# A change to a kernel

A Trainium2 kernel in Tile. Each change is traced through the code before it is run; then its result is given, and at the end why.

## The inputs

The reference program's inputs, by name, type and shape:

~~~text
L0_attn_x: float32 [2, 1024, 512]
L0_attn_Wq: float32 [512, 512]
L0_attn_bq: float32 [512]
L0_attn_Wk: float32 [128, 512]
L0_attn_bk: float32 [128]
L0_attn_Wv: float32 [128, 512]
L0_attn_bv: float32 [128]
L0_attn_Wo: float32 [512, 512]
L0_attn_bo: float32 [512]
L0_ffn_gate_w: float32 [1408, 512]
L0_ffn_up_w: float32 [1408, 512]
L0_ffn_down_w: float32 [512, 1408]
L0_ffn_gate_s: float32 [1408]
L0_ffn_up_s: float32 [1408]
L0_ffn_down_s: float32 [512]
~~~

## The kernel

This version passes the check below.

~~~python
import math
import concourse.bass as bass
import concourse.tile as tile
from concourse import mybir
from concourse.masks import make_identity
F32 = mybir.dt.float32
I32 = mybir.dt.int32
F32R = mybir.dt.float32r
AF = mybir.ActivationFunctionType
ALU = mybir.AluOpType
AX = mybir.AxisListType
PSUM = bass.MemoryType.PSUM
DRAM = bass.MemoryType.DRAM
P = 128
B, T, D = 2, 1024, 512
HQ, HKV, HD = 32, 8, 16
G = HQ // HKV
E = 32
INTER = 1408
NT = T // P
NC = D // P
NF = INTER // P
W = D + 2 * HKV * HD
QK = D + HKV * HD
KV = D + HKV * HD
HALF = 512
NH = T // HALF
TH = HALF // P
SCALE = 1.0 / math.sqrt(HD)
EPS = 1e-5
UNITS = [(b, qh, g) for b in range(B) for qh in range(NH) for g in range(HKV)]
US = NT
STEPS = len(UNITS) * US
QS = HKV * US
RING = 5
PIECES = 3 * NF
LOW = 0xFFF
LEAD = 12
def attn_ffn_kernel(tc, x, wqkv, bqkv, wo, bo, rope, wg, wu, wd, gs, us, ds, out):
    nc = tc.nc
    def pool(name, bufs=1, **kw):
        return tc.alloc_tile_pool(name=name, bufs=bufs, **kw)
    base = pool("base")
    dram = pool("dram", space=DRAM)
    dram2 = pool("dram2", 2, space=DRAM)
    ap1 = pool("ap1")
    ap2 = pool("ap2", 2)
    ap4 = pool("ap4", 4)
    ap3 = pool("ap3", 3)
    wp = pool("wp", RING, side="right")
    qp1 = pool("qp1", side="right")
    qp2 = pool("qp2", 2, side="right")
    qp4 = pool("qp4", 4, side="right")
    sp4 = pool("sp4", 4, side="right")
    ps_q = pool("ps_q", 4, space=PSUM)
    ps_a0 = pool("ps_a0", 4, space=PSUM)
    psf = [(ps_q, "pf")]
    def bank(name, shape=(P, HALF)):
        p, tag = psf[0]
        return p.tile(list(shape), F32, tag=tag, name=name)
    ident = base.tile([P, P], F32, name="ident")
    make_identity(nc, ident)
    wqkv_sb = qp1.tile([P, NC, W], F32, name="wqkv_sb")
    bcol = qp1.tile([P, QK // P], F32, name="bcol")
    bv_sb = qp1.tile([P, W - KV], F32, name="bv_sb")
    rope_sb = qp1.tile([P, NT, 2, HD], F32, name="rope_sb")
    XS = {}
    def load_x(b, t):
        if b == 0:
            if t % TH == 0:
                XS["first"] = ap3.tile([P, TH, D], F32, tag="prob", name="xs0")
            XS[b, t] = XS["first"][:, t % TH, :]
        else:
            XS[b, t] = qp4.tile([P, D], F32, tag="xs", name="xs")
        nc.sync.dma_start(out=XS[b, t], in_=x[b, t * P : (t + 1) * P, :])
    def load_wqkv(n0, n1):
        nc.sync.dma_start(out=wqkv_sb[:, :, n0:n1], in_=wqkv[:, :, n0:n1])
    nc.sync.dma_start(out=rope_sb, in_=rope)
    for t in range(TH):
        load_x(0, t)
    for t in range(TH, NT):
        load_x(0, t)
    load_wqkv(D, KV)
    nc.sync.dma_start(out=bcol, in_=bqkv[:, 0:QK].rearrange("o (m p) -> p (o m)", p=P))
    load_wqkv(0, P)
    load_wqkv(KV, W)
    nc.sync.dma_start(out=bv_sb, in_=bqkv[:, KV:W].to_broadcast([P, W - KV]))
    load_wqkv(P, D)
    wo_sb = base.tile([P, NC, D], F32, name="wo_sb")
    bo_sb = base.tile([P, D], F32, name="bo_sb")
    dsb = base.tile([P, D], F32, name="dsb")
    gst = base.tile([P, NF], F32, name="gst")
    ust = base.tile([P, NF], F32, name="ust")
    gs2 = base.tile([P, NF], F32, name="gs2")
    mhalf = base.tile([P, 1], F32, name="mhalf")
    nc.gpsimd.memset(mhalf, -0.5)
    def load_weights():
        nc.sync.dma_start(out=wo_sb, in_=wo)
        nc.sync.dma_start(out=bo_sb, in_=bo.to_broadcast([P, D]))
        nc.sync.dma_start(out=dsb, in_=ds.to_broadcast([P, D]))
        nc.sync.dma_start(out=gst, in_=gs)
        nc.sync.dma_start(out=ust, in_=us)
        nc.gpsimd.tensor_scalar(gs2, gst, 0.5, None, ALU.mult)
    qT, kT = [], []
    for b in range(B):
        qT_b = dram.tile([NH, 2, 2 * D, HALF], F32, name=f"qT{b}")
        kT_b = dram.tile([2 * HKV * HD, T], F32, name=f"kT{b}")
        qT.append(qT_b)
        kT.append(kT_b)
    x1d = dram.tile([B * T, D], F32, name="x1d")
    vas, mts = [], []
    for b in range(B):
        va = ap1.tile([P, NT, HKV, HD, 2], F32, name=f"va{b}")
        nc.gpsimd.memset(va, 1.0)
        vas.append(va)
    ones = ap1.tile([P, P], F32R, name="ones")
    nc.gpsimd.memset(ones.bitcast(F32), 1.0)
    for i in range(2):
        mt = ap1.tile([P, HALF], F32R, name=f"mt{i}")
        nc.gpsimd.memset(mt.bitcast(F32), 0.0)
        mts.append(mt)
    wsd = dram.tile([PIECES, P, D], F32, name="wsd")
    low = ap1.tile([P, D], I32, name="low")
    flag = base.tile([1, 1], I32, name="flag")
    nc.gpsimd.memset(low, 0)
    SW, SR = {}, {}
    def piece_load(i):
        if i >= PIECES:
            return
        SW[i] = sp4.tile([P, D], F32, tag="sw", name="sw")
        if i < 2 * NF:
            f, up = divmod(i, 2)
            nc.sync.dma_start(
                out=SW[i].rearrange("p (c n) -> p c n", n=P),
                in_=(wu if up else wg)[:, :, f * P : (f + 1) * P],
            )
        else:
            nc.sync.dma_start(out=SW[i], in_=wd[:, i - 2 * NF, :])
    def piece_round(i):
        w = SW.pop(i)
        SR[i] = sp4.tile([P, D], F32R, tag="sr", name="sr")
        nc.scalar.copy(SR[i], w)
        nc.vector.scalar_tensor_tensor(
            low, w.bitcast(I32), LOW, low, ALU.bitwise_and, ALU.bitwise_or
        )
    def piece_store(i):
        nc.sync.dma_start(out=wsd[i], in_=SR.pop(i).bitcast(F32))
    def low_flag():
        red = ap1.tile([P, 1], I32, name="red")
        fl = dram.tile([P, 1], I32, name="fl")
        flr = ap1.tile([1, P], I32, name="flr")
        nc.vector.tensor_reduce(red, low, AX.X, ALU.max)
        nc.sync.dma_start(out=fl, in_=red)
        nc.sync.dma_start(out=flr, in_=fl.rearrange("p o -> o p"))
        after(4, lambda: nc.vector.tensor_reduce(flag, flr, AX.X, ALU.max))
    later = {}
    early = {}
    now = [0]
    def after(n, f):
        later.setdefault(now[0] + n, []).append(f)
    XT, QB = {}, {}
    swap = [(i ^ (HD // 2)) for i in range(E)]
    cosT = qp1.tile([P, T], F32, name="cosT")
    sinT = qp1.tile([P, T], F32, name="sinT")
    def rope_turn():
        rep = qp1.tile([P, NT * 2, P // HD, HD], F32, name="rep")
        nc.vector.tensor_copy(
            rep,
            rope_sb.rearrange("p t s d -> p (t s) d")
            .unsqueeze(2)
            .to_broadcast([P, NT * 2, P // HD, HD]),
        )
        for i, tab in enumerate((cosT, sinT)):
            for half in range(NH):
                pt = bank("pt")
                for t in range(TH):
                    row = rep[:, (half * TH + t) * 2 + i, :, :]
                    nc.tensor.transpose(
                        pt[:, t * P : (t + 1) * P],
                        row.rearrange("p h d -> p (h d)"),
                        ident,
                    )
                nc.scalar.copy(tab[:, half * HALF : (half + 1) * HALF], pt)
    def x_turn(b, t):
        half = t // TH
        if t % TH == 0:
            XT[b, half] = qp2.tile([P, NC, HALF], F32, tag="xT", name="xT")
        xs = XS.pop((b, t))
        pt = bank("pt", (P, NC, P))
        for c in range(NC):
            nc.tensor.transpose(pt[:, c, :], xs[:, c * P : (c + 1) * P], ident)
        to = XT[b, half][:, :, (t % TH) * P : (t % TH + 1) * P]
        if b == 0 and t % 2:
            nc.vector.tensor_copy(to, pt)
        else:
            nc.scalar.copy(to, pt)
    def qk_block(b, half, m, c0=0, c1=NC, fast=False):
        if c0 == 0:
            QB["p"] = bank("pq")
        pq = QB["p"]
        for c in range(c0, c1):
            nc.tensor.matmul(
                pq,
                wqkv_sb[:, c, m * P : (m + 1) * P],
                XT[b, half][:, c, :],
                start=c == 0,
                stop=c == NC - 1,
            )
        if c1 < NC:
            return
        ns = slice(half * HALF, (half + 1) * HALF)
        q = qp2.tile([P, HALF], F32, tag="q", name="q")
        rot = qp1.tile([P, HALF], F32, tag="rot", name="rot")
        t1 = qp1.tile([P, HALF], F32, tag="t1", name="t1")
        hi = qp2.tile([P, HALF], F32R, tag="hi", name="hi")
        lo = qp2.tile([P, HALF], F32R, tag="lo", name="lo")
        nc.scalar.activation(q, pq, AF.Identity, bias=bcol[:, m : m + 1])
        e = nc.vector if fast else nc.gpsimd
        nc.gpsimd.tensor_tensor(t1, q, cosT[:, ns], ALU.mult)
        def rest():
            nc.vector.stream_shuffle(rot, q, swap)
            e.tensor_tensor(rot, rot, sinT[:, ns], ALU.mult)
            e.tensor_tensor(t1, t1, rot, ALU.add)
            (nc.scalar.copy if fast else nc.gpsimd.tensor_copy)(hi, t1)
            e.tensor_tensor(lo, t1, hi.bitcast(F32), ALU.subtract)
        def store():
            for i, h in enumerate((hi, lo)):
                if m == D // P:
                    nc.sync.dma_start(
                        out=kT[b].rearrange("(p r) n -> p r n", r=2)[:, i, ns], in_=h.bitcast(F32)
                    )
                else:
                    nc.sync.dma_start(
                        out=qT[b][half, i, m * 2 * P : (m + 1) * 2 * P, :].rearrange(
                            "(p r) n -> p r n", r=2
                        ),
                        in_=h.bitcast(F32).unsqueeze(1).to_broadcast([P, 2, HALF]),
                    )
        if fast:
            rest()
            store()
        else:
            after(1, rest)
            after(3, store)
    def v_block(b, half):
        pv = bank("pv", (P, TH, HKV * HD))
        for t in range(TH):
            for c in range(NC):
                nc.tensor.matmul(
                    pv[:, t, :],
                    XT[b, half][:, c, t * P : (t + 1) * P],
                    wqkv_sb[:, c, KV:W],
                    start=c == 0,
                    stop=c == NC - 1,
                )
        nc.vector.tensor_tensor(
            vas[b][:, half * TH : (half + 1) * TH, :, :, 0],
            pv.rearrange("p t (g d) -> p t g d", d=HD),
            bv_sb.rearrange("p (g d) -> p g d", d=HD).unsqueeze(1).to_broadcast([P, TH, HKV, HD]),
            ALU.add,
        )
    KS, QH, QL, MX = {}, {}, {}, {}
    def prep(u):
        b, qh, g = UNITS[u]
        KS[u] = ap3.tile([P, T], F32R, tag="KS", name="KS")
        QH[u] = ap3.tile([P, HALF], F32R, tag="QH", name="QH")
        QL[u] = ap3.tile([P, HALF], F32R, tag="QL", name="QL")
        for j in range(G):
            nc.sync.dma_start(
                out=KS[u][j * E : (j + 1) * E, :].bitcast(F32), in_=kT[b][g * E : (g + 1) * E, :]
            )
        for i, op in enumerate((QH[u], QL[u])):
            nc.sync.dma_start(out=op.bitcast(F32), in_=qT[b][qh, i, g * P : (g + 1) * P, :])
    PA, PB = {}, {}
    def max_pass(n, j, i):
        u, s = divmod(n, US)
        t, half = divmod(s, NH)
        if u not in MX:
            MX[u] = ap2.tile([P, TH, G, NH], F32, tag="mx", name="mx")
        r = slice(j * E, (j + 1) * E)
        if i == 0:
            PA[n, j] = ps_a[0].tile([P, HALF], F32, tag="pa", name="pa")
        nc.tensor.matmul(
            PA[n, j],
            (QH, QL)[i][u][r, t * P : (t + 1) * P],
            KS[u][r, half * HALF : (half + 1) * HALF],
            start=i == 0,
            stop=i == 1,
        )
        if i == 1:
            nc.vector.tensor_reduce(MX[u][:, t, j, half : half + 1], PA.pop((n, j)), AX.X, ALU.max)
    def max_rows(u):
        neg = ap2.tile([P, TH, G], F32, tag="neg", name="neg")
        nc.vector.tensor_reduce(neg, MX.pop(u), AX.X, ALU.max, negate=True)
        mm = ap2.tile([P, G, 2, TH], F32R, tag="mm", name="mm")
        hi, lo = (mm[:, :, i, :].rearrange("p j t -> p t j") for i in range(2))
        nc.vector.tensor_copy(hi, neg)
        nc.vector.tensor_tensor(lo, neg, hi.bitcast(F32), ALU.subtract)
        mr = ap2.tile([P, E], F32, tag="mr", name="mr")
        nc.vector.transpose(mr, mm.bitcast(F32).rearrange("p j i t -> p (j i t)"))
        md = dram2.tile([E, P], F32, tag="md", name="md")
        for k in range(P // E):
            nc.sync.dma_start(out=md[:, k * E : (k + 1) * E], in_=mr[k * E : (k + 1) * E, :])
        rows = md.rearrange("(j i t) n -> i j (t n)", j=G, i=2)
        for i in range(2):
            nc.sync.dma_start(out=mts[u % 2][i : P : E, :].bitcast(F32), in_=rows[i])
    def exp_pass(n, j, i, prob, alone=False):
        u, kc = divmod(n, US)
        r = slice(j * E, (j + 1) * E)
        if i == 0:
            pa = alone and (j == G - 1) != (n % 2)
            PB[n, j] = (ps_a[0] if pa else ps_b).tile(
                [P, HALF], F32, tag="pa" if pa else "pb", name="pb"
            )
        nc.tensor.matmul(
            PB[n, j],
            ones[r, :] if i == 2 else KS[u][r, kc * P : (kc + 1) * P],
            (QH[u], QL[u], mts[u % 2])[i][r, :],
            start=i == 0,
            stop=i == 2,
        )
        if i == 2:
            nc.scalar.activation(prob[:, j, :], PB.pop((n, j)), AF.Exp, scale=SCALE)
    PV, PVN, NUM = {}, {}, {}
    def av(n, prob):
        u, kc = divmod(n, US)
        b, qh, g = UNITS[u]
        done = PVN[u] = PVN.get(u, -1) + 1
        if done == 0:
            PV[u] = ps_v.tile([P, HALF], F32, tag="pv", name="pv")
        for j in range(G):
            nc.tensor.matmul(
                PV[u][j * E : (j + 1) * E, :],
                vas[b][:, kc, g, :, :].rearrange("p d o -> p (d o)"),
                prob[:, j, :],
                start=done == 0,
                stop=done == US - 1,
            )
        if done == US - 1:
            unit_out(u)
    def unit_out(u):
        b, qh, g = UNITS[u]
        q = u // HKV
        o = ap1.tile([P, HALF], F32, tag="o", name="o")
        nc.scalar.copy(o, PV.pop(u))
        if g % 2 == 0:
            NUM[q, g // 2] = ap4.tile([P, HALF], F32, tag="num", name="num")
            NUM["den"] = ap1.tile([P, HALF], F32, tag="den", name="den")
        num, den = NUM[q, g // 2], NUM["den"]
        r0 = (g % 2) * G * HD
        rows = slice(r0, r0 + G * HD)
        nc.sync.dma_start(out=num[rows, :], in_=o[0:P:2, :])
        nc.sync.dma_start(out=den[rows, :], in_=o[1:P:2, :])
        if g % 2:
            c = now[0] // 2
            for k in range(TH):
                ns = slice(k * P, (k + 1) * P)
                f = lambda ns=ns: nc.vector.reciprocal(den[:, ns], den[:, ns])
                if g == HKV - 1:
                    after(k // 2 + 1, f)
                else:
                    early.setdefault(c + 2 + k // 2, []).append(f)
            f = lambda: nc.vector.tensor_tensor(num, num, den, ALU.mult)
            if g == HKV - 1:
                after(3, f)
            else:
                early.setdefault(c + 4, []).append(f)
    XQ, FP = {}, {}
    DONE = set()
    LASTQ = B * NH - 1
    def load_residual(q, t):
        b, qh = divmod(q, NH)
        XQ[q, t] = fp5.tile([P, D], F32, tag="xq", name="xq")
        r = qh * TH + t
        nc.sync.dma_start(out=XQ[q, t], in_=x[b, r * P : (r + 1) * P, :])
        nc.gpsimd.tensor_tensor(XQ[q, t], XQ[q, t], bo_sb, ALU.add)
    WT, ASKED = {}, [0]
    def ask_weights(n):
        while ASKED[0] <= min(n, B * NH * 2 * NF - 1):
            i = ASKED[0]
            WT[i] = wp.tile([P, NC, P], F32R, tag="wt", name="wt")
            nc.sync.dma_start(
                out=WT[i].bitcast(F32).rearrange("p c n -> p (c n)"), in_=wsd[i % (2 * NF)]
            )
            ASKED[0] += 1
    def sums(row):
        st = fp2.tile([P, 6], F32, tag="st", name="st")
        mv = fp2.tile([P, 2], F32, tag="mv", name="mv")
        nc.vector.bn_stats(st, row)
        nc.vector.bn_aggr(mv, st)
        rs = fp2.tile([P, 1], F32, tag="rs", name="rs")
        nc.gpsimd.tensor_scalar(rs, mv[:, 1:2], EPS, None, ALU.add)
        nc.gpsimd.tensor_tensor(rs, rs, mhalf, ALU.pow)
        return mv, rs
    def norm(row, e):
        mv, rs = sums(row)
        e.tensor_scalar(row, row, mv[:, 0:1], rs, ALU.subtract, ALU.mult)
    def project(q, t):
        py = bank("py")
        for c in range(NC):
            nc.tensor.matmul(
                py,
                NUM[q, c][:, t * P : (t + 1) * P],
                wo_sb[:, c, :],
                start=c == 0,
                stop=c == NC - 1,
            )
        if q == LASTQ:
            row = XQ[q, t]
            nc.vector.tensor_tensor(row, py, row, ALU.add)
            mv, rs = sums(row)
            after(
                1,
                lambda: nc.vector.tensor_scalar(
                    row, row, mv[:, 0:1], rs, ALU.subtract, ALU.mult
                ),
            )
            return
        nc.vector.tensor_tensor(XQ[q, t], py, XQ[q, t], ALU.add)
        after(1, lambda: norm(XQ[q, t], nc.gpsimd))
    def x1_turn(q, t):
        if t == 0:
            FP["x1"] = [fp1.tile([P, NC, HALF], F32R, tag=f"x1{i}", name=f"x1{i}") for i in "hl"]
        px = bank("px", (P, NC, P))
        for c in range(NC):
            nc.tensor.transpose(px[:, c, :], XQ[q, t][:, c * P : (c + 1) * P], ident)
        hi, lo = (x[:, :, t * P : (t + 1) * P] for x in FP["x1"])
        nc.scalar.copy(hi, px)
        nc.vector.tensor_tensor(lo, px, hi.bitcast(F32), ALU.subtract)
        r = q * TH + t
        nc.sync.dma_start(out=x1d[r * P : (r + 1) * P, :], in_=XQ[q, t])
    def hidden(q, f, up):
        i = (q * NF + f) * 2 + up
        w = WT.pop(i)
        p = bank("pg")
        for c in range(NC):
            for k, x1 in enumerate(FP["x1"]):
                nc.tensor.matmul(
                    p,
                    w[:, c, :],
                    x1[:, c, :],
                    start=c == 0 and k == 0,
                    stop=c == NC - 1 and k == 1,
                )
        ask_weights(i + RING - 1)
        if not up:
            if f == 0:
                FP["h"] = [
                    fp1.tile([P, NF, HALF], F32R, tag=f"h{i}", name=f"h{i}") for i in "hl"
                ]
            th = FP["tmp"].tile([P, HALF], F32, tag="th", name="th")
            z = FP["z"] = FP["tmp"].tile([P, HALF], F32, tag="z", name="z")
            nc.scalar.activation(th, p, AF.Tanh, scale=gs2[:, f : f + 1])
            nc.scalar.mul(z, p, gs2[:, f : f + 1])
            after(
                1, lambda: nc.vector.scalar_tensor_tensor(z, th, 1.0, z, ALU.add, ALU.mult)
            )
            return
        hi, lo = (h[:, f, :] for h in FP["h"])
        z = FP["z"]
        pus = FP["tmp"].tile(
            [P, HALF], F32, tag="pus" if q == LASTQ else "th", name="pus"
        )
        nc.scalar.mul(pus, p, ust[:, f : f + 1])
        def rest():
            nc.gpsimd.tensor_tensor(z, pus, z, ALU.mult)
            if q == LASTQ:
                nc.scalar.copy(hi, z)
                nc.vector.tensor_tensor(lo, z, hi.bitcast(F32), ALU.subtract)
            else:
                nc.gpsimd.tensor_copy(hi, z)
                nc.gpsimd.tensor_tensor(lo, z, hi.bitcast(F32), ALU.subtract)
        after(1, rest)
    def down(q, t, f0=0, f1=NF):
        if f0 == 0:
            FP["d", t] = bank("pd")
        pd = FP["d", t]
        for f in range(f0, f1):
            for k, h in enumerate(FP["h"]):
                nc.tensor.matmul(
                    pd,
                    h[:, f, t * P : (t + 1) * P],
                    wd_sb[:, f, :],
                    start=f == 0 and k == 0,
                    stop=f == NF - 1 and k == 1,
                )
        if f1 < NF:
            return
        ys = fp1.tile([P, D], F32, tag="ys", name="ys")
        if q == LASTQ:
            nc.vector.tensor_tensor(ys, pd, dsb, ALU.mult)
            nc.vector.tensor_tensor(XQ[q, t], ys, XQ[q, t], ALU.add)
            norm(XQ[q, t], nc.vector)
        else:
            nc.scalar.copy(ys, pd)
            nc.gpsimd.tensor_tensor(ys, ys, dsb, ALU.mult)
            nc.gpsimd.tensor_tensor(XQ[q, t], ys, XQ[q, t], ALU.add)
            after(1, lambda: norm(XQ[q, t], nc.gpsimd))
        def store():
            b, qh = divmod(q, NH)
            r = qh * TH + t
            nc.sync.dma_start(out=out[b, r * P : (r + 1) * P, :], in_=XQ.pop((q, t)))
            for i in range(TH):
                if (q + 1, i) not in XQ and q < LASTQ and (q + 1, i) not in DONE:
                    if i <= t + (q + 1 == LASTQ):
                        DONE.add((q + 1, i))
                        load_residual(q + 1, i)
        after(1 if q == LASTQ else 2 if now[0] >= STEPS else 5, store)
    fill = [lambda a=(0, half, m): qk_block(*a) for half, m in ((0, 2), (0, 3))]
    fill += [lambda m=m: qk_block(0, 1, m) for m in range(QK // P - 1)]
    def two_turns(t):
        for i in (t, t + 1):
            x_turn(1, i)
            if i + TH < NT:
                load_x(1, i + TH)
    for half in range(NH):
        fill += [lambda t=half * TH + i: two_turns(t) for i in (0, 2)]
        fill += [lambda a=(1, half, m): qk_block(*a) for m in (QK // P - 1, *range(QK // P - 1))]
        fill.append(lambda half=half: v_block(1, half))
    fill = [(0, f) for f in fill]
    def quarter(q):
        first = (q + 1) * QS // 2 + 3
        fs = [lambda t=t: (project(q, t), project(q, t + 1)) for t in (0, 2)]
        fs += [lambda t=t: (x1_turn(q, t), x1_turn(q, t + 1)) for t in (0, 2)]
        for f in range(NF):
            for up in (0, 1):
                fs.append(lambda a=(q, f, up): hidden(*a))
        downs = [(t, 0, NF) for t in range(TH)]
        if q == LASTQ:
            downs[:2] = [(0, 0, NF - 1), (1, 0, NF - 1), (0, NF - 1, NF), (1, NF - 1, NF)]
        for a in downs:
            fs.append(lambda a=a: down(q, *a))
        return [(first, f) for f in fs]
    PHASES = 4 + 2 * NF + TH
    DOWNS = TH
    order = tc.manual_schedule()
    order.__enter__()
    for t in range(TH):
        x_turn(0, t)
    rope_turn()
    for t in range(TH, NT):
        x_turn(0, t)
    qk_block(0, 0, D // P, fast=True)
    qk_block(0, 1, D // P, fast=True)
    qk_block(0, 0, 0, fast=True)
    for half in range(NH):
        v_block(0, half)
    prep(0)
    prep(1)
    ps_a = [ps_a0]
    for n in range(LEAD):
        now[0] = n - LEAD
        for a in "0a 1a 0b 1b 2a 3a 2b 3b".split():
            max_pass(n, int(a[0]), "ab".index(a[1]))
        for f in later.pop(now[0], ()):
            f()
        if n % US == US - 1:
            max_rows(n // US)
        if n == 2:
            qk_block(0, 0, 1)
        if n == 7:
            prep(2)
    for t in range(4):
        load_x(1, t)
    for p in (ps_a0, ps_q):
        p.release()
    ps_a[0] = pool("ps_a", 4, space=PSUM)
    ps_b = pool("ps_b", 3, space=PSUM)
    ps_v = pool("ps_v", 1, space=PSUM)
    psf[0] = (ps_a[0], "pa")
    load_weights()
    for i in range(4):
        piece_load(i)
    WITH_FILL = """F B2a0 B0a0 A3a1 A1a0 B2b0 B0b0 A3b1 A1b0 B2c0 B0c0 A3a0 B1a1 V0 B1b1 A3b0 A0a0
        B2a1 B1c1 B3a0 A0a1 B2b1 A1a1 B3b0 B2c1 A0b1 A1b1 B3c0 V1 A2a0 A0b0 B1a0 B3a1 A2a1 B0a1 B3b1
        B1b0 A2b0 B0b1 B1c0 B3c1 A2b1 B0c1""".split()
    NO_FILL = """A1a1 A2a0 A1a0 A2b0 B3a0 A1b0 B3b0 B0a0 A1b1 B3c0 B0b0 A3a1 B0c0 V0 B1a0 A0a0 A3b1 B2a1
        B1b0 A0a1 B3a1 B2b1 B1c0 A0b1 B3b1 B2c1 V1 B3c1 B1a1 A0b0 B2a0 B1b1 A3a0 A3b0 B1c1 B2b0 B2c0
        A2a1 A2b1 B0a1 B0b1 B0c1""".split()
    NO_A = """F B0a0 B1a0 B2a0 B3a0 B0b0 B1b0 B2b0 B3b0 B0c0 B1c0 B2c0 B3c0 V0 B0a1 B1a1 B2a1 B3a1 B0b1
        B1b1 B2b1 B3b1 B0c1 B1c1 B2c1 B3c1 V1""".split()
    def v_hook(n):
        now[0] = n
        for f in later.pop(n, ()):
            f()
    before = None
    for c in range(STEPS // 2):
        probs = {}
        pieces = [i for i in (2 * c - 4, 2 * c - 3) if 0 <= i < PIECES]
        for i in pieces:
            piece_round(i)
        if pieces:
            after(1, lambda ps=pieces: [(piece_store(i), piece_load(i + 4)) for i in ps])
        for f in early.pop(c, ()):
            f()
        alone = 2 * c + LEAD >= STEPS
        has_fill = bool(fill) and fill[0][0] <= c
        if c >= (STEPS - QS) // 2:
            has_fill = has_fill and len(fill) > 2
        for s in NO_A if alone else WITH_FILL if has_fill else NO_FILL:
            if s == "F":
                if has_fill:
                    fill.pop(0)[1]()
                    while c < (STEPS - QS) // 2 and (rest := len(fill) % PHASES) and QS // 2 - 1 - c % (QS // 2) < rest < DOWNS:
                        fill.pop(0)[1]()
                continue
            n = 2 * c + int(s[-1])
            if s[0] == "V":
                v_hook(n)
                if before is not None:
                    av(n - 2, before[n - 2])
                continue
            j, i = int(s[1]), "abc".index(s[2])
            if s[0] == "A":
                max_pass(n + LEAD, j, i)
                continue
            if i == 2 and n not in probs:
                probs[n] = ap3.tile([P, G, HALF], F32, tag="prob", name="prob")
            exp_pass(n, j, i, probs.get(n), alone)
        before = probs
        u, s = divmod(2 * c + 1, US)
        if s == US - 1 and u + 3 < len(UNITS):
            prep(u + 3)
        if (2 * c + 1 + LEAD) % US == US - 1 and not alone:
            max_rows((2 * c + 1 + LEAD) // US)
        if c == QS // 2 - 10:
            low_flag()
        if c == QS // 2 - 6:
            sp4.release()
            qp4.release()
            qp2.release()
            qp1.release()
            fp1 = pool("fp1", side="right")
            fp2 = pool("fp2", 2, side="right")
            fp5 = pool("fp5", 5, side="right")
            wd_sb = fp1.tile([P, NF, D], F32R, name="wd_sb")
            nc.sync.dma_start(
                out=wd_sb.bitcast(F32), in_=wsd[2 * NF : PIECES].rearrange("f p n -> p f n")
            )
            FP["tmp"] = fp1
            ask_weights(RING - 1)
            for t in range(TH):
                load_residual(0, t)
            for q in range(B * NH - 1):
                fill.extend(quarter(q))
    for n, prob in sorted(before.items()):
        v_hook(n + 2)
        av(n, prob)
    for p in (ps_v, ps_b, ps_a[0], ap3):
        p.release()
    FP["tmp"] = tp2 = pool("tp2", 2)
    ps_x = pool("ps_x", 8, space=PSUM)
    psf[0] = (ps_x, "px")
    rest = fill[-2:]
    del fill[-2:]
    last = quarter(LASTQ)
    while later:
        v_hook(min(later))
    fill += [rest[0], last[0], rest[1], *last[1:4]]
    n = 2 * STEPS
    def drain():
        nonlocal n
        while fill or later:
            v_hook(n)
            if fill:
                fill.pop(0)[1]()
            n += 1
    drain()
    fill += last[4:]
    drain()
    order.__exit__(None, None, None)
    for p in (ps_x, fp5, fp2, fp1, wp, tp2, ap4, ap2, ap1):
        p.release()
    general = nc.values_load(flag[0:1, 0:1])
    with tc.If(general != 0):
        feed_forward(tc, x1d, wg, wu, wd, gs2, ust, dsb, mhalf, ident, out)
    for p in (dram2, dram, base):
        p.release()
def feed_forward(tc, x1d, wg, wu, wd, gs2, ust, dsb, mhalf, ident, out):
    nc = tc.nc
    one = tc.alloc_tile_pool(name="g_one", bufs=1)
    two = tc.alloc_tile_pool(name="g_two", bufs=2)
    ps = tc.alloc_tile_pool(name="g_ps", bufs=2, space=PSUM)
    wgf = one.tile([P, NC, INTER], F32, name="wgf")
    wuf = one.tile([P, NC, INTER], F32, name="wuf")
    wdf = one.tile([P, NF, D], F32, name="wdf")
    for w, src in ((wgf, wg), (wuf, wu), (wdf, wd)):
        nc.sync.dma_start(out=w, in_=src)
    for q in range(B * NH):
        b, qh = divmod(q, NH)
        rows = one.tile([P, TH, D], F32, tag="rows", name="rows")
        nc.sync.dma_start(
            out=rows, in_=x1d[q * HALF : (q + 1) * HALF, :].rearrange("(t p) d -> p t d", p=P)
        )
        xT = one.tile([P, NC, HALF], F32, tag="xT", name="xT")
        for t in range(TH):
            pt = ps.tile([P, NC, P], F32, tag="pt", name="pt")
            for c in range(NC):
                nc.tensor.transpose(pt[:, c, :], rows[:, t, c * P : (c + 1) * P], ident)
            nc.scalar.copy(xT[:, :, t * P : (t + 1) * P], pt)
        h = one.tile([P, NF, HALF], F32, tag="h", name="h")
        for f in range(NF):
            pgu = []
            for w, tag in ((wgf, "pg"), (wuf, "pu")):
                p = ps.tile([P, HALF], F32, tag=tag, name=tag)
                for c in range(NC):
                    nc.tensor.matmul(
                        p, w[:, c, f * P : (f + 1) * P], xT[:, c, :], start=c == 0, stop=c == NC - 1
                    )
                pgu.append(p)
            th = two.tile([P, HALF], F32, tag="th", name="th")
            z = two.tile([P, HALF], F32, tag="z", name="z")
            nc.scalar.activation(th, pgu[0], AF.Tanh, scale=gs2[:, f : f + 1])
            nc.scalar.mul(z, pgu[0], gs2[:, f : f + 1])
            nc.vector.scalar_tensor_tensor(z, th, 1.0, z, ALU.add, ALU.mult)
            nc.scalar.mul(h[:, f, :], pgu[1], ust[:, f : f + 1])
            nc.gpsimd.tensor_tensor(h[:, f, :], h[:, f, :], z, ALU.mult)
        for t in range(TH):
            pd = ps.tile([P, D], F32, tag="pg", name="pd")
            for f in range(NF):
                nc.tensor.matmul(
                    pd, h[:, f, t * P : (t + 1) * P], wdf[:, f, :], start=f == 0, stop=f == NF - 1
                )
            ys = two.tile([P, D], F32, tag="ys", name="ys")
            nc.vector.tensor_tensor(ys, pd, dsb, ALU.mult)
            nc.vector.tensor_tensor(ys, ys, rows[:, t, :], ALU.add)
            st = two.tile([P, 6], F32, tag="st", name="st")
            mv = two.tile([P, 2], F32, tag="mv", name="mv")
            rs = two.tile([P, 1], F32, tag="rs", name="rs")
            nc.vector.bn_stats(st, ys)
            nc.vector.bn_aggr(mv, st)
            nc.gpsimd.tensor_scalar(rs, mv[:, 1:2], EPS, None, ALU.add)
            nc.gpsimd.tensor_tensor(rs, rs, mhalf, ALU.pow)
            nc.vector.tensor_scalar(ys, ys, mv[:, 0:1], rs, ALU.subtract, ALU.mult)
            r = qh * TH + t
            nc.sync.dma_start(out=out[b, r * P : (r + 1) * P, :], in_=ys)
    for p in (ps, two, one):
        p.release()
def _laid_out(i):
    import numpy as np
    def chunks(w):
        wt = np.asarray(w).T
        return np.ascontiguousarray(wt.reshape(-1, P, wt.shape[1]).transpose(1, 0, 2))
    qkv = [np.asarray(i[f"L0_attn_{k}"]) for k in ("Wq", "Wk", "Wv")]
    bias = [np.asarray(i[f"L0_attn_{k}"]) for k in ("bq", "bk", "bv")]
    inv = (1.0 / np.float32(10000.0) ** (np.arange(0, HD, 2, dtype=np.float32) / np.float32(HD))).astype(
        np.float32
    )
    ang = np.arange(T, dtype=np.float32)[:, None] * inv[None, :]
    cos, sin = np.cos(ang), np.sin(ang)
    rope = np.stack([np.concatenate([cos, cos], 1), np.concatenate([-sin, sin], 1)], 1)
    rope = rope.astype(np.float32).reshape(NT, P, 2, HD).transpose(1, 0, 2, 3)
    return {
        "x": np.asarray(i["L0_attn_x"]),
        "wqkv": chunks(np.concatenate(qkv, 0)),
        "bqkv": np.concatenate(bias)[None, :],
        "wo": chunks(i["L0_attn_Wo"]),
        "bo": np.asarray(i["L0_attn_bo"])[None, :],
        "rope": rope,
        "wg": chunks(i["L0_ffn_gate_w"]),
        "wu": chunks(i["L0_ffn_up_w"]),
        "wd": chunks(i["L0_ffn_down_w"]),
        "gs": np.asarray(i["L0_ffn_gate_s"]).reshape(NF, P).T,
        "us": np.asarray(i["L0_ffn_up_s"]).reshape(NF, P).T,
        "ds": np.asarray(i["L0_ffn_down_s"])[None, :],
    }
def kernel(**inputs):
    import numpy as np
    import concourse.bacc as bacc
    from concourse.bass_utils import run_bass_kernel_spmd
    nc = bacc.Bacc("TRN2", target_bir_lowering=False, num_devices=1)
    arrays, args = {}, []
    for name, a in _laid_out(inputs).items():
        a = np.ascontiguousarray(a)
        arrays[f"in_{name}_dram"] = a
        args.append(
            nc.dram_tensor(f"in_{name}_dram", a.shape, mybir.dt.from_np(a.dtype), kind="ExternalInput").ap()
        )
    args.append(nc.dram_tensor("out_0_dram", (B, T, D), F32, kind="ExternalOutput").ap())
    with tile.TileContext(nc) as tc:
        attn_ffn_kernel(tc, *args)
    r = run_bass_kernel_spmd(nc, [arrays], core_ids=[0])
    return r.results[0]["out_0_dram"]
~~~

## The check

Each version is built for the chip and then run in the instruction-level simulator with its race detector on. The run must end, and the outputs must be finite and agree with the reference within bounds. A version can fail by a data race, a semaphore race, a deadlock, NaN or inf, wrong values, a read of memory that it has not written, or a refusal by the build. The simulator fills memory that was never written with NaN and refuses most reads of bytes that still belong to an earlier tile. Tile gives a tile its slot at its first write; tiles of one tag take their slots in the order in which the code first writes them, while other ready work may be reordered; a deadlock over slots is found when the kernel is built.

## Change 1, to the kernel above

~~~diff
--- before.py
+++ after.py
@@ -52,8 +52,8 @@
     qp2 = pool("qp2", 2, side="right")
     qp4 = pool("qp4", 4, side="right")
     sp4 = pool("sp4", 4, side="right")
+    ps_a0 = pool("ps_a0", 4, space=PSUM)
     ps_q = pool("ps_q", 4, space=PSUM)
-    ps_a0 = pool("ps_a0", 4, space=PSUM)
     psf = [(ps_q, "pf")]
     def bank(name, shape=(P, HALF)):
         p, tag = psf[0]
@@ -78,11 +78,11 @@
     nc.sync.dma_start(out=rope_sb, in_=rope)
     for t in range(TH):
         load_x(0, t)
-    for t in range(TH, NT):
-        load_x(0, t)
     load_wqkv(D, KV)
     nc.sync.dma_start(out=bcol, in_=bqkv[:, 0:QK].rearrange("o (m p) -> p (o m)", p=P))
     load_wqkv(0, P)
+    for t in range(TH, NT):
+        load_x(0, t)
     load_wqkv(KV, W)
     nc.sync.dma_start(out=bv_sb, in_=bqkv[:, KV:W].to_broadcast([P, W - KV]))
     load_wqkv(P, D)
@@ -162,25 +162,25 @@
     swap = [(i ^ (HD // 2)) for i in range(E)]
     cosT = qp1.tile([P, T], F32, name="cosT")
     sinT = qp1.tile([P, T], F32, name="sinT")
-    def rope_turn():
-        rep = qp1.tile([P, NT * 2, P // HD, HD], F32, name="rep")
-        nc.vector.tensor_copy(
-            rep,
-            rope_sb.rearrange("p t s d -> p (t s) d")
+    rep = qp1.tile([P, NT * 2, P // HD, HD], F32, name="rep")
+    def rope_rows(half, e):
+        ts = slice(half * TH * 2, (half + 1) * TH * 2)
+        e.tensor_copy(
+            rep[:, ts, :, :],
+            rope_sb.rearrange("p t s d -> p (t s) d")[:, ts, :]
             .unsqueeze(2)
-            .to_broadcast([P, NT * 2, P // HD, HD]),
+            .to_broadcast([P, TH * 2, P // HD, HD]),
         )
-        for i, tab in enumerate((cosT, sinT)):
-            for half in range(NH):
-                pt = bank("pt")
-                for t in range(TH):
-                    row = rep[:, (half * TH + t) * 2 + i, :, :]
-                    nc.tensor.transpose(
-                        pt[:, t * P : (t + 1) * P],
-                        row.rearrange("p h d -> p (h d)"),
-                        ident,
-                    )
-                nc.scalar.copy(tab[:, half * HALF : (half + 1) * HALF], pt)
+    def rope_turn(half, i):
+        pt = bank("pt")
+        for t in range(TH):
+            row = rep[:, (half * TH + t) * 2 + i, :, :]
+            nc.tensor.transpose(
+                pt[:, t * P : (t + 1) * P],
+                row.rearrange("p h d -> p (h d)"),
+                ident,
+            )
+        nc.scalar.copy((cosT, sinT)[i][:, half * HALF : (half + 1) * HALF], pt)
     def x_turn(b, t):
         half = t // TH
         if t % TH == 0:
@@ -190,39 +190,46 @@
         for c in range(NC):
             nc.tensor.transpose(pt[:, c, :], xs[:, c * P : (c + 1) * P], ident)
         to = XT[b, half][:, :, (t % TH) * P : (t % TH + 1) * P]
-        if b == 0 and t % 2:
+        if b == 0 and t < TH and t % 2:
             nc.vector.tensor_copy(to, pt)
         else:
             nc.scalar.copy(to, pt)
-    def qk_block(b, half, m, c0=0, c1=NC, fast=False):
+    def qk_block(b, half, m, c0=0, c1=NC, t0=0, t1=TH, way="pool", direct=None):
         if c0 == 0:
             QB["p"] = bank("pq")
-        pq = QB["p"]
+        w = (t1 - t0) * P
+        pq = QB["p"][:, 0:w]
         for c in range(c0, c1):
             nc.tensor.matmul(
                 pq,
                 wqkv_sb[:, c, m * P : (m + 1) * P],
-                XT[b, half][:, c, :],
+                XT[b, half][:, c, t0 * P : t1 * P],
                 start=c == 0,
                 stop=c == NC - 1,
             )
         if c1 < NC:
             return
-        ns = slice(half * HALF, (half + 1) * HALF)
-        q = qp2.tile([P, HALF], F32, tag="q", name="q")
-        rot = qp1.tile([P, HALF], F32, tag="rot", name="rot")
-        t1 = qp1.tile([P, HALF], F32, tag="t1", name="t1")
-        hi = qp2.tile([P, HALF], F32R, tag="hi", name="hi")
-        lo = qp2.tile([P, HALF], F32R, tag="lo", name="lo")
+        n0 = half * HALF + t0 * P
+        ns = slice(n0, n0 + w)
+        q = qp2.tile([P, HALF], F32, tag="q", name="q")[:, 0:w]
+        rot = qp2.tile([P, HALF], F32, tag="rot", name="rot")[:, 0:w]
+        t1_ = qp2.tile([P, HALF], F32, tag="t1", name="t1")[:, 0:w]
+        hi = qp2.tile([P, HALF], F32R, tag="hi", name="hi")[:, 0:w]
+        lo = qp2.tile([P, HALF], F32R, tag="lo", name="lo")[:, 0:w]
         nc.scalar.activation(q, pq, AF.Identity, bias=bcol[:, m : m + 1])
-        e = nc.vector if fast else nc.gpsimd
-        nc.gpsimd.tensor_tensor(t1, q, cosT[:, ns], ALU.mult)
-        def rest():
+        e = nc.vector if way == "fast" else nc.gpsimd
+        nc.gpsimd.tensor_tensor(t1_, q, cosT[:, ns], ALU.mult)
+        def rotate():
             nc.vector.stream_shuffle(rot, q, swap)
             e.tensor_tensor(rot, rot, sinT[:, ns], ALU.mult)
-            e.tensor_tensor(t1, t1, rot, ALU.add)
-            (nc.scalar.copy if fast else nc.gpsimd.tensor_copy)(hi, t1)
-            e.tensor_tensor(lo, t1, hi.bitcast(F32), ALU.subtract)
+            e.tensor_tensor(t1_, t1_, rot, ALU.add)
+            (nc.gpsimd.tensor_copy if way == "pool" else nc.scalar.copy)(hi, t1_)
+            if direct:
+                direct(0, hi)
+        def low_half():
+            e.tensor_tensor(lo, t1_, hi.bitcast(F32), ALU.subtract)
+            if direct:
+                direct(1, lo)
         def store():
             for i, h in enumerate((hi, lo)):
                 if m == D // P:
@@ -231,20 +238,21 @@
                     )
                 else:
                     nc.sync.dma_start(
-                        out=qT[b][half, i, m * 2 * P : (m + 1) * 2 * P, :].rearrange(
+                        out=qT[b][half, i, m * 2 * P : (m + 1) * 2 * P, t0 * P : t1 * P].rearrange(
                             "(p r) n -> p r n", r=2
                         ),
-                        in_=h.bitcast(F32).unsqueeze(1).to_broadcast([P, 2, HALF]),
+                        in_=h.bitcast(F32).unsqueeze(1).to_broadcast([P, 2, w]),
                     )
-        if fast:
-            rest()
-            store()
-        else:
-            after(1, rest)
-            after(3, store)
-    def v_block(b, half):
-        pv = bank("pv", (P, TH, HKV * HD))
-        for t in range(TH):
+        if way == "fast":
+            return rotate, low_half, store
+        after(1, rotate)
+        after(1, low_half)
+        after(3, store)
+    def v_block(b, half, t0=0, t1=TH):
+        if t0 == 0:
+            QB["v"] = bank("pv", (P, TH, HKV * HD))
+        pv = QB["v"]
+        for t in range(t0, t1):
             for c in range(NC):
                 nc.tensor.matmul(
                     pv[:, t, :],
@@ -253,6 +261,8 @@
                     start=c == 0,
                     stop=c == NC - 1,
                 )
+        if t1 < TH:
+            return
         nc.vector.tensor_tensor(
             vas[b][:, half * TH : (half + 1) * TH, :, :, 0],
             pv.rearrange("p t (g d) -> p t g d", d=HD),
@@ -260,26 +270,48 @@
             ALU.add,
         )
     KS, QH, QL, MX = {}, {}, {}, {}
-    def prep(u):
-        b, qh, g = UNITS[u]
+    def operands(u):
         KS[u] = ap3.tile([P, T], F32R, tag="KS", name="KS")
         QH[u] = ap3.tile([P, HALF], F32R, tag="QH", name="QH")
         QL[u] = ap3.tile([P, HALF], F32R, tag="QL", name="QL")
+    def prep(u):
+        b, qh, g = UNITS[u]
+        operands(u)
         for j in range(G):
             nc.sync.dma_start(
                 out=KS[u][j * E : (j + 1) * E, :].bitcast(F32), in_=kT[b][g * E : (g + 1) * E, :]
             )
         for i, op in enumerate((QH[u], QL[u])):
             nc.sync.dma_start(out=op.bitcast(F32), in_=qT[b][qh, i, g * P : (g + 1) * P, :])
+    def first_k(half):
+        def f(i, h):
+            for j in range(G):
+                nc.sync.dma_start(
+                    out=KS[0][j * E + i : (j + 1) * E : 2, half * HALF : (half + 1) * HALF].bitcast(F32),
+                    in_=h[0:HD, :].bitcast(F32),
+                )
+        return f
+    def first_q(t0, t1):
+        def f(i, h):
+            for r in range(2):
+                nc.sync.dma_start(
+                    out=(QH, QL)[i][0][r:P:2, t0 * P : t1 * P].bitcast(F32),
+                    in_=h[0 : G * HD, :].bitcast(F32),
+                )
+        return f
     PA, PB = {}, {}
+    def a_bank(k):
+        k %= sum(len_ for _, len_ in ps_a)
+        p = ps_a[0][0] if k < ps_a[0][1] else ps_a[1][0]
+        return p.tile([P, HALF], F32, tag="pa", name="pa")
     def max_pass(n, j, i):
         u, s = divmod(n, US)
-        t, half = divmod(s, NH)
+        half, t = divmod(s, TH)
         if u not in MX:
             MX[u] = ap2.tile([P, TH, G, NH], F32, tag="mx", name="mx")
         r = slice(j * E, (j + 1) * E)
         if i == 0:
-            PA[n, j] = ps_a[0].tile([P, HALF], F32, tag="pa", name="pa")
+            PA[n, j] = a_bank(n * G + j)
         nc.tensor.matmul(
             PA[n, j],
             (QH, QL)[i][u][r, t * P : (t + 1) * P],
@@ -309,7 +341,7 @@
         r = slice(j * E, (j + 1) * E)
         if i == 0:
             pa = alone and (j == G - 1) != (n % 2)
-            PB[n, j] = (ps_a[0] if pa else ps_b).tile(
+            PB[n, j] = (ps_a[0][0] if pa else ps_b).tile(
                 [P, HALF], F32, tag="pa" if pa else "pb", name="pb"
             )
         nc.tensor.matmul(
@@ -506,8 +538,7 @@
                         DONE.add((q + 1, i))
                         load_residual(q + 1, i)
         after(1 if q == LASTQ else 2 if now[0] >= STEPS else 5, store)
-    fill = [lambda a=(0, half, m): qk_block(*a) for half, m in ((0, 2), (0, 3))]
-    fill += [lambda m=m: qk_block(0, 1, m) for m in range(QK // P - 1)]
+    fill = [lambda m=m: qk_block(0, 1, m) for m in range(QK // P - 1)]
     def two_turns(t):
         for i in (t, t + 1):
             x_turn(1, i)
@@ -535,39 +566,66 @@
     DOWNS = TH
     order = tc.manual_schedule()
     order.__enter__()
-    for t in range(TH):
-        x_turn(0, t)
-    rope_turn()
+    rope_rows(0, nc.vector)
+    rope_rows(1, nc.gpsimd)
+    x_turn(0, 0)
+    x_turn(0, 1)
+    rope_turn(0, 0)
+    x_turn(0, 2)
+    rope_turn(0, 1)
+    x_turn(0, 3)
+    operands(0)
+    ka, kb, kc = qk_block(0, 0, D // P, way="fast", direct=first_k(0))
+    qa, qb, qc = qk_block(0, 0, 0, t0=0, t1=2, way="fast", direct=first_q(0, 2))
+    ka()
+    qa()
+    kb()
+    qb()
+    kc()
+    qc()
+    qd, qe, qf = qk_block(0, 0, 0, t0=2, t1=TH, way="fast", direct=first_q(2, TH))
+    qd()
+    qe()
+    qf()
     for t in range(TH, NT):
         x_turn(0, t)
-    qk_block(0, 0, D // P, fast=True)
-    qk_block(0, 1, D // P, fast=True)
-    qk_block(0, 0, 0, fast=True)
-    for half in range(NH):
-        v_block(0, half)
-    prep(0)
-    prep(1)
-    ps_a = [ps_a0]
+    for i in range(2):
+        rope_turn(1, i)
+    ps_q.release()
+    ps_a1 = pool("ps_a1", 2, space=PSUM)
+    ps_q = pool("ps_q", 2, space=PSUM)
+    psf[0] = (ps_q, "pf")
+    ps_a = [(ps_a0, 4), (ps_a1, 2)]
+    now[0] = -LEAD
+    beside = [lambda c=c: qk_block(0, 1, D // P, c, c + 2, way="act", direct=first_k(1)) for c in (0, 2)]
+    beside += [lambda c=c: qk_block(0, 0, 1, c, c + 2, way="act") for c in (0, 2)]
+    beside += [lambda a=(0, 0, t): v_block(*a, a[2] + 2) for t in (0, 2)]
+    beside += [lambda c=c: qk_block(0, 0, 2, c, c + 2, way="act") for c in (0, 2)]
+    beside += [lambda a=(0, 1, t): v_block(*a, a[2] + 2) for t in (0, 2)]
+    beside += [lambda c=c: qk_block(0, 0, 3, c, c + 2, way="act") for c in (0, 2)]
+    beside.pop(0)()
     for n in range(LEAD):
         now[0] = n - LEAD
-        for a in "0a 1a 0b 1b 2a 3a 2b 3b".split():
+        for a in "0a 1a 2a 3a 0b 1b 2b 3b".split():
             max_pass(n, int(a[0]), "ab".index(a[1]))
+        if beside:
+            beside.pop(0)()
         for f in later.pop(now[0], ()):
             f()
         if n % US == US - 1:
             max_rows(n // US)
-        if n == 2:
-            qk_block(0, 0, 1)
-        if n == 7:
+        if n == 5:
+            prep(1)
+        if n == 9:
             prep(2)
     for t in range(4):
         load_x(1, t)
-    for p in (ps_a0, ps_q):
+    for p in (ps_q, ps_a1, ps_a0):
         p.release()
-    ps_a[0] = pool("ps_a", 4, space=PSUM)
+    ps_a[:] = [(pool("ps_a", 4, space=PSUM), 4)]
     ps_b = pool("ps_b", 3, space=PSUM)
     ps_v = pool("ps_v", 1, space=PSUM)
-    psf[0] = (ps_a[0], "pa")
+    psf[0] = (ps_a[0][0], "pa")
     load_weights()
     for i in range(4):
         piece_load(i)
@@ -646,7 +704,7 @@
     for n, prob in sorted(before.items()):
         v_hook(n + 2)
         av(n, prob)
-    for p in (ps_v, ps_b, ps_a[0], ap3):
+    for p in (ps_v, ps_b, ps_a[0][0], ap3):
         p.release()
     FP["tmp"] = tp2 = pool("tp2", 2)
     ps_x = pool("ps_x", 8, space=PSUM)
~~~

### Trace

1. Hunks in order.
   - `ps_a0` is allocated below `ps_q` in PSUM.
   - The loads of x 4..7 move behind `load_wqkv(0, P)`.
   - `rep` moves outward; `rope_turn` splits into `rope_rows(half, e)` and `rope_turn(half, i)`.
   - `x_turn` uses VectorE only for `t < TH`.
   - `qk_block` gains t0/t1, `way` and `direct`; `rot` and `t1` move from qp1 to qp2.
   - `v_block` splits by t through `QB["v"]`.
   - `operands`, `first_k` and `first_q` fill KS/QH/QL[0] from SBUF.
   - `a_bank` rotates over a list of pools; `max_pass` uses `half, t = divmod(s, TH)`.
   - Fill loses two blocks; the prologue is rewritten with `beside`, `ps_a1` (2 banks) and a smaller `ps_q` (2).
   - `ps_a[0]` becomes `ps_a[0][0]`.

2. PSUM stack. First 4 + 4 = 8 banks. `ps_q.release()` removes the top pool, then `ps_a1` 2 and `ps_q` 2 go above `ps_a0`: 8 again. Release order `(ps_q, ps_a1, ps_a0)` is top first, followed by 4 + 3 + 1 = 8. `bank` reads `psf[0]`, which is reset both times.

3. SBUF bytes per partition during attention.
   - base 13056, ap1 27680, ap2 896, ap4 8192, ap3 3 × 16384 = 49152, wp 10240.
   - qp1 12288 + 32 + 512 + 1024 + 8192 (tables) + 8192 (rep) = 30240.
   - qp2 2 × (8192 + 5 × 2048) = 36864; qp4 8192; sp4 16384.
   - The sum is 200896. About 208 KiB is 212992, so some 12 KB stay free. The feed-forward pools are untouched.

4. Rope. `rope_rows(0)` writes rep rows 0..7 and `rope_rows(1)` rows 8..15; the source slice has TH*2 = 8 rows, matching `[P, TH * 2, P // HD, HD]`. `rope_turn(half, i)` reads row `(half*4+t)*2+i`: at most 7 for half 0 and 15 for half 1. GpSimd touches only SBUF here. Are the tables ready for the first K block? `rope_turn(0, 0)` and `rope_turn(0, 1)` precede it, and the half-1 turns precede `beside.pop(0)()`.

5. First K and Q blocks. All four `x_turn(0, 0..3)` come first. K uses w = 512; Q uses w = 256 twice, with `pq = QB["p"][:, 0:w]` and XT columns 0:256 then 256:512. Store shapes: the qT slice rearranges to [128, 2, 256], and the input broadcasts to `[P, 2, w]`. They agree.

6. Slots of hi/lo/rot/t1_ (2 each). K takes one and Q(0,2) the other. Q(2,4) first writes t1_ after `kb()` has read K's; its hi comes in `qd()`, after `kc()` emitted K's store. No first write precedes, in code order, the last read that frees its slot, so no cycle forms.

7. Does the direct path give the same bytes as the DRAM path? kT row 2p+i is h_i[p]; for g = 0 rows 0..31 use p 0..15. `KS[0][j * E + i : (j + 1) * E : 2]` from `h[0:HD]` gives exactly that in every j. qT row 2p+r is h[p], and `[r:P:2]` from `h[0:64]` gives that for 128 rows. The step is in dim 0, so the partition rule of the Trainium skill's SBUF page holds.

8. Prologue timing. One entry of `beside` goes before the loop, so trip n runs entry n+1.
   - n=0: K half 1 finishes with now = -12; rotate and low_half have key -11 (n=1), store has key -9 (n=3).
   - n=1,2: m=1, rotate n=3, store n=5. n=3,4: V half 0.
   - n=5,6: m=2, rotate n=7, store n=9. n=7,8: V half 1.
   - n=9,10: m=3, rotate n=11, store key 1, met by `v_hook(1)` in c=0.
   - At key -9 K's store was appended before m=1's rotate. Each hi is stored before its slot is needed.

9. Is half 1 of KS[0] written before use? `half, t = divmod(s, TH)` makes n=0..3 read columns 0:512 only. Trip n=4 is the first with half 1; the DMAs of `first_k(1)` were emitted at n=1, and Tile orders the data dependency. Trip n=2 reads QH columns 256:384, loaded by `first_q(2, TH)`. mx is written at `[t, j, half]` over all 8 pairs, so `max_rows(0)` at n=7 reads a full tile.

10. Preps. `prep(1)` at n=5 needs kT halves 0 and 1 (prologue, n=3) and qT m=0 in both column parts (`qc`, `qf`). `prep(2)` at n=9 needs m=1, stored at n=5. `prep(4)` at the end of unit 1 needs m=2 (n=9); `prep(6)` at the end of unit 3 needs m=3 (key 1). `prep(8)` at c=23 needs half 1 m=0, which fill makes in c=0. KS has three slots for units 0, 1, 2; `prep(3)` follows unit 0's last exp_pass.

11. `a_bank`. k mod 6: n=0 takes four `ps_a0` slots; n=1 takes k=4,5 in `ps_a1`, then two `ps_a0` slots. Four groups are open while the a-passes run, and the preceding trip's four reduces have already been emitted. The four row tiles of one trip lie in four different banks, so the PSUM page's warning about different row tiles in one bank is met; reuse waits for the VectorE read. With the single pool k mod 4 is always below 4, and `ps_a[1]` is never indexed.

12. Split accumulation. `qk_block(..., 2, 4)` reuses `QB["p"]`, and no other qk block comes between its halves. max_pass matmuls between them write other banks, so a `start` there cannot clear these bits. In `v_block` each t group is finished before the next `start` in its bank; completed sums keep their data, as only bits are cleared. The 2-slot `pf` tag is enough, because each tile is evacuated before the next but one.

13. Fill length is 4 + 16 = 20; it ends by c=19, with its stores before the release at c=26. At c=16 the length after the pop is 3, and 31-16 = 15 < 3 is false, so no extra pop occurs. XT[1,0] comes at c=4, after every reader of XT[0,0]; XT[1,1] comes after fill's four half-1 blocks. c=0 calls rotate at key 0 and c=1 at key 2: hi of m=3 is stored at key 1, before c=1's rotate needs the slot.

14. x loads. The half-1 tile is the second of three `prob` slots, so moving its DMAs makes none wait. Inside `qk_block` the name `t1` is now the bound and every tensor use reads `t1_`. Scalar copies into F32R tiles in SBUF match forms such as `nc.scalar.copy(SR[i], w)`. V tiles are complete by n=8, before av in c=1.

15. Weighing. The riskiest new access is max_pass reading KS[0] columns 512:1024, written late by `direct=first_k(1)`; `half, t = divmod(s, TH)` together with `after(1, rotate)` closes it. Space, PSUM order, slots and indices all closed. The forecast is that the version passes.

Verdict before the run: it passes the check (chance of passing: 88 in 100).

### Result

The version passed the check.

## Why change 1 passed

A near version deadlocked:

~~~text
DeadlockException: Deadlock detected!
Tile hi_249 (needed by I-256, InstTensorCopy from kernel.py::221) is waiting for a slot of tag 'hi' (without tag= or offset=, a tile's tag is its name) of pool 'qp2' (bufs=2); all of that tag's slots are held by hi_203, hi_215.
If the tiles on a line above must be live at the same time, raise bufs= for their tag or give some of them another tag.
  line 826, in kernel: with tile.TileContext(nc) as tc:
~~~

From that version to this one (the hunks that bear on the fault; 2 others are left out):

~~~diff
--- before.py
+++ after.py
@@ -572,12 +582,14 @@
     kb()
     qb()
+    kc()
+    qc()
     qd, qe, qf = qk_block(0, 0, 0, t0=2, t1=TH, way="fast", direct=first_q(2, TH))
     qd()
     qe()
-    kc()
-    qc()
     qf()
     for t in range(TH, NT):
         x_turn(0, t)
+    for i in range(2):
+        rope_turn(1, i)
     ps_q.release()
     ps_a1 = pool("ps_a1", 2, space=PSUM)
~~~

`hi` has two slots in `qp2`, and three of its tiles are first written around the first K block and the two halves of the first Q block: in `ka()`, `qa()` and `qd()`. Each tile is last read by its own `store`, returned as `kc`, `qc` or `qf`. The passing text calls `kc()` and `qc()` before the second Q block, so the reads that free both slots precede `qd()`, and the reads for `lo` likewise precede `qe()`.

The near version called `qd()` and `qe()` first and `kc()`, `qc()` after them. Its message says `hi_249`, needed by I-256, waits while `hi_203` and `hi_215` hold all slots. Those are likely the K tile and the first Q tile, and I-256 likely the copy into `hi` inside `qd()`. Under `tc.manual_schedule()` the releasing stores stood on the `nc.sync` queue behind the direct DMAs of `qd()`, which read the `hi` tile that needed a slot, so nothing could move. The build found this, so no program reached a chip.

The rule is from the message and the code: with `bufs=2`, under a manual schedule, the third first write of a tag must follow, in code order, the last read of one of the two holders where those last reads would otherwise stand on their engine's queue behind work that reads the new tile. The `beside` blocks keep it too: K's half-1 store has key -9 and was appended before the rotate of `m=1` at that key. The simulator pass settles nothing about the chip; there it is not run.

The trace in hindsight. The forecast was right. Step 6 decided it: `qd()` comes "after `kc()` emitted K's store". Step 15 ranked the late half of `KS[0]` as riskier, but step 6 had closed the place where the near version broke.

Step 7 is false in "so the partition rule of the Trainium skill's SBUF page holds": that rule is for compute engines and wants a step of exactly one row, while these DMAs step two. The rule that applies is in the skill's DMA page, which takes the partition from dim 0. The copied rows are still right.

Recounted and agreeing: 200896 bytes, the `beside` keys, bank rotation 4, 5, 0, 1, and 20 fill entries. The result settles space, PSUM release order and slot order for the build. No step rested on left-out lines.

To carry over. When a block is split into returned pieces under a manual schedule, list for each tag the first writes and the last read of every tile, stores included, and check that with `bufs=2` the third first write comes after the last read of one of the first two.
